# A change to a kernel

A Trainium2 kernel in raw Bass. Each change is traced through the code before it is run; then its result is given, and at the end why.

## The inputs

From the reference program:

~~~python
kernel_name = 'mk_gnn_ffn_d2_gnn_r16_5e4a3f'
~~~

The reference program's inputs, by name, type and shape:

~~~text
x: float32 [3125, 256]
src: int32 [53125]
dst: int32 [53125]
L0_gnn_Wl0: float32 [256, 512]
L0_gnn_bl0: float32 [512]
L0_gnn_Wr0: float32 [256, 512]
L0_gnn_gamma0: float32 [512]
L0_gnn_beta0: float32 [512]
L0_gnn_Wl1: float32 [512, 512]
L0_gnn_bl1: float32 [512]
L0_gnn_Wr1: float32 [512, 512]
L0_gnn_gamma1: float32 [512]
L0_gnn_beta1: float32 [512]
L0_gnn_Wl2: float32 [512, 256]
L0_gnn_bl2: float32 [256]
L0_gnn_Wr2: float32 [512, 256]
L0_gnn_gamma2: float32 [256]
L0_gnn_beta2: float32 [256]
L0_ffn_W_fx: float32 [256, 512]
L0_ffn_b_fx: float32 [512]
L0_ffn_W_x: float32 [256, 512]
L0_ffn_b_x: float32 [512]
L0_ffn_W_slice: float32 [64, 64]
L0_ffn_b_slice: float32 [64]
L0_ffn_W_q: float32 [64, 64]
L0_ffn_W_k: float32 [64, 64]
L0_ffn_W_v: float32 [64, 64]
L0_ffn_W_out: float32 [512, 256]
L0_ffn_b_out: float32 [256]
L0_ffn_temperature: float32 [1, 8, 1, 1]
L1_gnn_W1: float32 [256, 256]
L1_gnn_b1: float32 [256]
L1_gnn_W2: float32 [256, 256]
L1_gnn_b2: float32 [256]
L1_gnn_a: float32 [1]
L1_ffn_Wr: float32 [256, 8]
L1_ffn_br: float32 [8]
L1_ffn_ln_g: float32 [8, 256]
L1_ffn_ln_b: float32 [8, 256]
L1_ffn_W1: float32 [8, 256, 1024]
L1_ffn_b1: float32 [8, 1024]
L1_ffn_W2: float32 [8, 1024, 256]
L1_ffn_b2: float32 [8, 256]
~~~

## The kernel

This version passes the check below. Parts that the changes do not touch are left out, as marked.

~~~python
import concourse.bass as bass
from concourse import mybir
from contextlib import ExitStack, contextmanager
P = 128
N = 3125
EDGES = 53125
F = 256
HID = 512
T = -(-N // P)
TAIL = N - (T - 1) * P
# ... lines 11 to 16 stand in the diff
GE = GQ * P
NG = EC // GQ
LOOK = 4
AROW = T * BC
ASIZE = NB * P * AROW
# ... lines 22 to 24 left out
HEADS, DH, G = 8, 64, 64
EXPERTS, EH = 8, 1024
# ... lines 27 to 31 left out
TR = 4 * P
EK = EH // P
EV = EK + 4
fp32, fp16, i32, u32 = mybir.dt.float32, mybir.dt.float16, mybir.dt.int32, mybir.dt.uint32
# ... lines 36 to 38 left out
        self.eng, self.sem, self.base, self.n, self.turn, self.per = eng, sem, 0, 0, None, 0
# ... lines 40 to 63 left out
def build(nc, x, src, dst, w, out):
    ctx = ExitStack()
    with ctx:
        def sb(name, shape, dt=fp32):
            return ctx.enter_context(nc.sbuf_tensor(name, shape, dt))
        def sem(name):
            return ctx.enter_context(nc.semaphore(name))
        def dram(name, shape, dt):
            return nc.dram_tensor(name, shape, dt, kind="Internal").ap()
        def runs(ap, **k):
            return ap.rearrange("p (a b) -> p a b", **k)
        at_flat = dram("at_counts", (ASIZE + GE, 1), fp16)
        ad_flat = dram("ad_counts", (ASIZE, 1), fp16)
        at = at_flat[0:ASIZE, :].rearrange("(b p r) a -> p b (r a)", b=NB, p=P)
        ad = ad_flat.rearrange("(b p r) a -> p b (r a)", b=NB, p=P)
        key_rows = dram("key_rows", (EC * P,), fp32)
        xn_rows = dram("xn_rows", (T * P, F), fp32)
        x_sum = dram("x_sum", (T * P + TR, F), fp32)
        evec_rows = dram("expert_vectors", (EXPERTS, P, EV), fp32)
        ring = sb("ring", [P, 8192])
        harena = sb("harena", [P, 12864])
        tarena = sb("tarena", [P, 4 * T * P + 2 * T])
        xrows = sb("xrows", [P, T, F])
# ... lines 87 to 95 left out
        ident16 = sb("ident16", [P, P], fp16)
# ... lines 97 to 112 left out
        chunk = [ring[:, :].bitcast(fp16)[:, q * BT * BC:(q + 1) * BT * BC].rearrange("p (s c) -> p s c", s=BT)
# ... lines 114 to 116 left out
        def halves(d):
            return (runs(h16[:, 0:T * d], a=T), runs(h16[:, T * d:2 * T * d], a=T))
        tfeat = tarena[:, 0:4 * T * P].rearrange("p (f n) -> p f n", f=4)
        zeros16 = tarena[:, :].bitcast(fp16)[:, 0:AROW]
# ... lines 121 to 133 stand in the diff
        ecount = ring[:, 7872:7872 + 4 * GQ].rearrange("p (a c) -> p a c", a=4)
        eshift = ring[:, 7904:7904 + 4 * GQ].rearrange("p (a c) -> p a c", a=4)
        eidx = ring[:, 7936:7936 + 4 * GQ].bitcast(i32).rearrange("p (a c) -> p a c", a=4)
        evalue = ring[:, 7968:7968 + 4 * GQ].bitcast(fp16)[:, 0:4 * GQ].rearrange("p (a c) -> p a c", a=4)
# ... lines 138 to 147 left out
        wl2 = wl[:, :].rearrange("p (d f) -> p d f", f=HID)
        wr2 = wr[:, :].rearrange("p (d f) -> p d f", f=HID)
        wr3 = wr[:, 0:1024].rearrange("p (d f) -> p d f", f=F)
        wl3 = wr[:, 1024:2048].rearrange("p (d f) -> p d f", f=F)
# ... lines 152 to 160 left out
        wqkv = harena[0:DH, 8704:8704 + 3 * DH].rearrange("p (k c) -> p k c", k=3)
        bfx = harena[0:1, 8896:8896 + HID]
# ... lines 163 to 165 left out
        bout = harena[:, 9472:9472 + F]
        bias_rep = harena[:, 11848:11848 + HID]
        weight_sum = late[:, 2600:2600 + HID]
        zero_row = harena[0:1, 9728:9728 + HID]
        wout = wl[0:DH, :].rearrange("p (h o) -> p h o", h=HEADS)
        wfx = wr[:, 0:1024].rearrange("p (d c) -> p d c", d=2)
        wconv = [wr[:, 1024 + k * 512:1536 + k * 512].rearrange("p (d c) -> p d c", d=2) for k in range(2)]
        bconv = [late[:, k * F:(k + 1) * F] for k in range(2)]
        slope = late[:, 512:513]
# ... lines 175 to 179 left out
        for k in range(2):
            c0 = k * T * (2 * F + 2)
# ... lines 182 to 185 left out
        wroute = late[:, 600:600 + 2 * EXPERTS].rearrange("p (d e) -> p d e", d=2)
        broute = late[0:1, 616:616 + EXPERTS]
        evec_in = late[0:96, 640:640 + P]
        evec = late[:, 768:768 + 96]
# ... lines 190 to 227 left out
        consts_ready, filled, edges_in, x_in, zero_ready, zeroed, vec_in = map(sem, (
            "consts_ready", "filled", "edges_in", "x_in", "zero_ready", "zeroed", "vec_in"))
        fold_in, fold_pe, fold_dve = map(sem, ("fold_in", "fold_pe", "fold_dve"))
        keyT_psum, keyT_ready, key_ready, key_stored = map(sem, ("keyT_psum", "keyT_ready", "key_ready", "key_stored"))
        krow_in = [sem(f"krow_in{s}") for s in range(LOOK)]
# ... lines 233 to 266 stand in the diff
        def two(ap):
            return ap.rearrange("p (h c) -> p h c", h=2)
        def three_stages(blocks, first, second, third, third_early=False):
# ... lines 270 to 296 left out
        def _(sp):
# ... lines 298 to 314 left out
            sp.wait_ge(scattered, NG * GQ * 16)
            def load_chunks(table, b, done):
                for q in range(NB):
                    sp.wait_ge(chunk_used[q], done)
                    sp.dma_start(chunk_flat[q], table[:, bass.ds(b, 1), q * BT * BC:(q + 1) * BT * BC].rearrange("p o e -> p (o e)")).then_inc(chunk_in[q], 16)
            for l in range(3):
# ... lines 321 to 328 stand in the diff
            for q in range(NB):
                sp.wait_ge(chunk_used[q], FIRST[3] + 4 * NB + 1)
# ... lines 331 to 341 stand in the diff
                sp.dma_start(w1e[s], w["L1_ffn_W1"][e, :, :].rearrange("e (d p) h -> p (e d) h", p=P)).then_inc(w1_in[s], 16)
                sp.dma_start(evc[s], evec_rows[e, :, :].rearrange("e p k -> p (e k)")).then_inc(e_in[s], 16)
                return e
            def load_second(e, s):
                sp.dma_start(w2e[s], w["L1_ffn_W2"][e, :, :].rearrange("e (k p) o -> p (e k) o", p=P)).then_inc(w2e_in[s], 16)
                sp.dma_start(b2e[s], w["L1_ffn_b2"][e, :].rearrange("e o -> (e o)").partition_broadcast(P)).then_inc(w2e_in[s], 16)
# ... lines 348 to 363 left out
        def _(pool):
# ... lines 365 to 394 left out
            with pool.Fori(0, NG // LOOK) as i:
                for s in range(LOOK):
                    pool.wait_ge(idx_ready, LOOK * i + (s + 1))
                    pool.nop(nofuse=True)
                    for q in range(GQ):
                        nc.gpsimd.indirect_dma_start(
                            out=at_flat, out_offset=bass.IndirectOffsetOnAxis(ap=eidx[:, s, q:q + 1], axis=0),
# ... lines 402 to 430 stand in the diff
                    pool.wait_ge(f_sw, b * BT + (i + 1))
# ... lines 432 to 438 stand in the diff
            with pool.Fori(0, NB) as b:
                for i in range(BT):
                    pool.wait_ge(tps, b * BT + (T + i + 1))
                    pool.nop(nofuse=True)
                    nc.gpsimd.tensor_copy(urow[:, i:i + 1, :], rows2[:, bass.ds(b * BT + i, 1), :]).then_inc(rows, 1)
# ... lines 444 to 451 left out
            pool.wait_ge(xn_stored, 16 * NB)
# ... lines 453 to 459 stand in the diff
                    pool.wait_ge(e_tps, c + 1)
                    gather_rows(c + 2)
                pool.wait_ge(e_y, c + 3)
                for i in range(CT):
                    j = c * CT + i
                    nc.gpsimd.indirect_dma_start(out=x_sum, out_offset=bass.IndirectOffsetOnAxis(ap=to_row[:, j:j + 1], axis=0),
                                                 in_=yrow[c % 2][:, i, :], in_offset=None, compute_op=ALU.add).then_inc(y_added, 16)
                pool.wait_ge(y_added, 16 * CT * (c + 1))
                pool.sem_inc(y_used, 1)
        @block.scalar
        def _(act):
            def wait(s, value):
# ... lines 472 to 480 stand in the diff
                act.sem_inc(ent[l][6], 1 if l == 0 else 4)
# ... lines 482 to 489 stand in the diff
            act.dma_start(temp_row, w["L0_ffn_temperature"].rearrange("a h b c -> a (h b c)")).then_inc(fold_in, 16)
            act.dma_start(bsl_row, w["L0_ffn_b_slice"].rearrange("(a g) -> a g", a=1)).then_inc(fold_in, 16)
            act.wait_ge(zero_ready, 1)
            for b in range(NB):
                act.dma_start(at[:, b, :], zeros16).then_inc(zeroed, 16)
            act.dma_start(at_flat[ASIZE:ASIZE + GE, :].rearrange("(p n) a -> p (n a)", p=P), zeros16[:, 0:GE // P]).then_inc(zeroed, 16)
            def ln_sqrt(k):
                wait(ln_var, k)
                nc.scalar.activation(ln_s[:, :], ln_r[:, :], ACT.Sqrt).then_inc(ln_std, 1)
            def bn_sqrt(k, n):
                wait(ln_var, k)
                nc.scalar.activation(bn_k[:, 1, 0:n], bn_k[:, 0, 0:n], ACT.Sqrt).then_inc(ln_std, 1)
# ... lines 502 to 508 stand in the diff
                return bass.ds(b * BC + h * HB, HB)
            def half_relu(l, b, h):
                nfo = DIMS[l][1]
                if not isinstance(b, int) or b > 0:
                    wait(ent[l][5], (b - 1) * (2 * nfo) + ((h + 1) * nfo + 1))
# ... lines 514 to 528 left out
            rows, hi, lo, tps, tcopied, rps, rdone = ent[0]
            hh, _ = halves(F)
            with act.Fori(0, NB) as b:
                for i in range(BT):
                    wait(rows, b * BT + (i + 1))
                    nc.scalar.activation(hh[:, bass.ds(b * BT + i, 1), :], urow[:, i:i + 1, :], ACT.Copy, scale=LN_SCALE).then_inc(hi, 1)
                wait(tps, b + 2)
                wait(rps, b * 4 + 1)
# ... lines 537 to 553 stand in the diff
                hh, _ = halves(HID)
                wait(bn_done, l)
                wait(sc_ready, l)
                def high_rows(b, tiles):
                    for i in tiles:
                        wait(tps, b * BT + (i + 2))
# ... lines 560 to 574 left out
                enter_block(0, False)
# ... lines 576 to 581 stand in the diff
                    nc.scalar.activation(w3norm, ps[:, 7, 200:201], ACT.Sqrt, scale=float(HID)).then_inc(c_norm, 1)
            rows, lo, tps = ent[3]
            wait(bn_done, 3)
            with act.Fori(0, NB) as b:
                wait(tps, b * BT + 1)
# ... lines 587 to 597 left out
            def f_copy(t, i):
                wait(f_tps, t + 1)
                nc.scalar.activation(feat[:, 0:2, i * P:(i + 1) * P], ps[:, 7, 0:F].rearrange("p (f c) -> p f c", f=2), ACT.Copy).then_inc(f_tcp, 1)
            def f_exps(t, i):
                wait(f_sub, t + 2)
                nc.scalar.activation(logit[:, i % 3, :], logit[:, i % 3, :], ACT.Exp).then_inc(f_exp, 1)
            def f_weights(t, i):
# ... lines 605 to 611 stand in the diff
                for i in range(BT):
                    wait(f_rps, b * BT + (i + 1))
                    nc.scalar.activation(feat[:, :, i * P:(i + 1) * P], tfeat[:, :, bass.ds(b * BC + i * P, P)], ACT.Copy).then_inc(f_slot, 1)
            ln_sqrt(6)
            wait(c_sum, 2)
# ... lines 617 to 656 left out
        def _(dve):
# ... lines 658 to 665 left out
            def step(ins):
                o.mark(ins)
                o.settle()
# ... lines 669 to 694 left out
            dve.wait_ge(fold_dve, 3)
            o.mark(V.tensor_tensor(bias_raw.rearrange("p (h g) -> p h g", h=HEADS), ps[0:1, 7, :].rearrange("p (h g) -> p h g", h=HEADS),
                                   bsl_row.unsqueeze(1).to_broadcast([1, HEADS, G]), ALU.add))
            for d in range(2):
                V.tensor_tensor(wxs[:, d, :].rearrange("p (h g) -> p h g", h=HEADS), ps[:, 5 + d, :].rearrange("p (h g) -> p h g", h=HEADS),
                                rtemp.unsqueeze(2).to_broadcast([P, HEADS, G]), ALU.mult).then_inc(fold_dve, 1)
# ... lines 701 to 706 stand in the diff
                o.mark(V.tensor_tensor(mean, st[1], st[4], ALU.add))
# ... lines 708 to 740 left out
            def edges_of(i, first):
                for s in range(LOOK):
                    dve.wait_ge(krow_in[s], 16 * (i + 1) if first else i * 16 + 16)
                    if not first:
                        dve.wait_ge(scattered, i * (LOOK * GQ * 16) + (s + 1 - LOOK) * (GQ * 16))
# ... lines 746 to 752 stand in the diff
                    dve.wait_ge(compared, (s + 1) if first else i * LOOK + (s + 1))
                    step(V.scalar_tensor_tensor(out=eshift[:, s, :], in0=ecount[:, s, :], scalar=float(GE + 1), in1=espare[:, four], op0=ALU.is_ge, op1=ALU.mult))
                    o.mark(V.tensor_scalar(evalue[:, s, :], ecount[:, s, :], float(GE), None, ALU.min))
                    V.tensor_tensor(eidx[:, s, :], eshift[:, s, :], ekey[:, four], ALU.add).then_inc(idx_ready, 1)
            dve.wait_ge(x_in, 32)
# ... lines 758 to 762 left out
            rows, hi, lo, tps, tcopied, rps, rdone = ent[0]
# ... lines 764 to 778 left out
            for l in range(3):
# ... lines 780 to 785 left out
                def aggregated(b, width):
# ... lines 787 to 811 left out
                    for fo in range(nfo):
                        dve.wait_ge(odone, b * nfo + (fo + 2))
                        for h in range(2):
                            c = HB if h == 0 else width
                            o.mark(V.bn_stats(bn_st[:, fo, bass.ds(b * 2 + h, 1), :].rearrange("p a s -> p (a s)"),
                                              tfeat[:, fo, bass.ds(b * BC + h * HB, c)]))
                with o.loop(NB - 1, 2 * nfo + (1 if l == 0 else 0)) as b:
                    aggregated(b, HB)
# ... lines 820 to 826 stand in the diff
                for fo in range(nfo):
                    o.mark(V.bn_aggr(bn_mv[:, fo, :], bn_st[:, fo, :, :].rearrange("p a s -> p (a s)")))
# ... lines 829 to 835 left out
                if l == 0:
                    bn_bound(0)
                    half_scale(1, 4)
# ... lines 839 to 846 stand in the diff
                            t = bass.ds(b * BT + i, 1)
                            V.scalar_tensor_tensor(out=hl[:, t, :], in0=ps[:, i % 4:i % 4 + 1, :], scalar=sc[:, 0:1], in1=hh[:, t, :],
                                                   op0=ALU.mult, op1=ALU.subtract).then_inc(lo, 1)
                elif l == 1:
                    rows, hi, lo, tps, tcopied, rps, rdone = ent[2]
# ... lines 852 to 857 left out
                    with dve.Fori(0, NB) as b:
                        for i in range(BT):
                            dve.wait_ge(hi, b * BT + (i + 2))
                            t = bass.ds(b * BT + i, 1)
                            V.scalar_tensor_tensor(out=hl[:, t, :], in0=ps[:, i % 4:i % 4 + 1, 0:F], scalar=sc[:, 0:1], in1=hh[:, t, :],
# ... lines 863 to 868 stand in the diff
                        V.tensor_tensor(xrows[:, r, :], ps[:, i % 4:i % 4 + 1, 0:F], xrows[:, r, :], ALU.add).then_inc(lo, 1)
# ... lines 870 to 874 left out
            dve.sem_inc(f_sub, 1)
            dve.sem_inc(f_x, 1)
            dve.sem_inc(c_read, BT)
            dve.sem_inc(conv[5], 1)
            dve.sem_inc(r_lgc, 1)
# ... lines 880 to 886 stand in the diff
                normalized(urow[:, i, :], t).then_inc(f_rows, 1)
            def f_shift(t, i):
                s = i % 3
                dve.wait_ge(f_lg, t + 2)
# ... lines 891 to 905 left out
            dve.wait_ge(f_lg, 1)
# ... lines 907 to 910 left out
            o.mark(V.tensor_copy(norm, ps[0:DH, 6, :]))
# ... lines 912 to 918 stand in the diff
                V.tensor_copy(part, ps[0:DH, 1 + k, :]).then_inc(f_dve, 1)
            dve.wait_ge(f_pe, 4)
            lg4 = ps[0:DH, 0, :].rearrange(H8, h=HEADS)
            a4 = att.rearrange(H8, h=HEADS)
            step(V.tensor_reduce(hmax[0:DH, 0, :], lg4, AX.X, ALU.max))
            V.tensor_tensor(a4, lg4, hmax[0:DH, 0, :].unsqueeze(2).to_broadcast([DH, HEADS, G]), ALU.subtract).then_inc(f_dve, 1)
# ... lines 925 to 946 left out
# ... lines 947 to 953 stand in the diff
# ... lines 954 to 1145 left out
        def _(pe):
# ... lines 1147 to 1173 left out
            ins.then_inc(fold_pe, 1)
# ... lines 1175 to 1181 stand in the diff
                            ins = M(ps[:, k + h, 0:HB], wr2[:, d, fo * P:(fo + 1) * P], feat[:, d, h * HB:(h + 1) * HB], start=(d == 0), stop=(d == 1))
                    ins.then_inc(rps, 1)
            def half_products(l, b, h, weights):
# ... lines 1185 to 1192 left out
            def enter_block(l, b, tile_rows, weights):
                rows, _, lo = ent[l][0:3]
                for h, tiles in ((0, (0, 1)), (1, (2, 3, 4))):
                    pe.wait_ge(rows, b * 8 + (4 * h + 4))
                    for i in tiles:
                        pe.wait_ge(lo, b * BT + (2 if i == 4 else 1))
# ... lines 1199 to 1209 stand in the diff
                        ins = nc.tensor.transpose(ps[:, 2 * f + c // 512, c % 512:c % 512 + P], urow[:, i, f * P:(f + 1) * P], ident[:, :])
                ins.then_inc(tps, 1)
                pe.wait_ge(tcopied, b + 2)
                products(b)
            def aggregate(l, b, k, width, at_rows=None):
# ... lines 1215 to 1218 left out
                for q in range(NB):
                    pe.wait_ge(chunk_in[q], n * 16 + 16)
                    order = [(s, f) for s in range(BT) for f in range(2)]
# ... lines 1222 to 1231 stand in the diff
                                for j in range(BT):
                                    for h in range(2):
                                        ins = M(ps[:, 4 + h, 0:HB], ones16[:, :], chunk[q][:, j, h * HB:(h + 1) * HB],
# ... lines 1235 to 1246 left out
            def mean_products(l, b, nfi, nfo):
                mean, ops, odone = agg[l]
# ... lines 1249 to 1255 stand in the diff
                    for h in range(2):
                        for d in range(nfi):
                            ins = M(ps[:, k + h, 0:HB], wl2[:, d, fo * P:(fo + 1) * P], feat[:, d, h * HB:(h + 1) * HB],
# ... lines 1259 to 1264 left out
                M(ps[:, 7, P:P + 1], ones[0:1, :], sc1[:, 2:3], start=True, stop=True).then_inc(sc_all, 1)
# ... lines 1266 to 1279 stand in the diff
                    ins = nc.tensor.transpose(ps[:, i % 4, f * P:(f + 1) * P], feat[:, f, i * P:(i + 1) * P], ident[:, :])
                ins.then_inc(ent[1][3], 1)
            with pe.Fori(0, NB) as b:
# ... lines 1283 to 1295 stand in the diff
            half_scale(2)
# ... lines 1297 to 1307 left out
            rows, lo, tps = ent[3]
# ... lines 1309 to 1316 left out
            pe.sem_inc(f_used, BT)
            pe.sem_inc(f_rps, BT)
# ... lines 1319 to 1325 stand in the diff
            M(ps[:, 0, :], ones[0:1, :], slice_bias[:, :], start=True, stop=True).then_inc(f_lg, 1)
            def f_turn(t, i):
                pe.wait_ge(f_rows, t + 1)
                pe.wait_ge(f_tcp, t + 1)
# ... lines 1330 to 1338 left out
            def f_tokens(t, i):
# ... lines 1340 to 1345 left out
                ins.then_inc(f_used, 1)
            three_stages(pe.Fori(1, NB), f_turn, f_logits, f_tokens)
            for k in range(2):
                M(ps[:, 4 + k, :], zero_row[:, 0:P], zero_row, start=False, stop=True)
            pe.wait_ge(f_sum, T + 1)
# ... lines 1351 to 1388 stand in the diff
                    pe.wait_ge(f_x, b * BT + (2 if i == 4 else 1))
# ... lines 1390 to 1392 left out
            def turned(b, i, rows, tps, tcp, base=0):
# ... lines 1394 to 1398 left out
            def conv_rows(k):
                rows, tps, tcp, xps, _, lo = conv
# ... lines 1401 to 1431 left out
            for c in range(4):
# ... lines 1433 to 1435 left out
                    pe.wait_ge(conv[5], (c // 2 + 1) * T + 1)
# ... lines 1437 to 1443 stand in the diff
                        pe.wait_ge(r_rows, t0 + (i + 1))
# ... lines 1445 to 1448 left out
                    if i >= 1:
# ... lines 1450 to 1453 left out
                        logits = ps[:, 7, j * EXPERTS:(j + 1) * EXPERTS]
# ... lines 1455 to 1509 left out
_INS = ["x", "src", "dst"]
def kernel(**inputs):
# ... lines 1512 to 1517 left out
    for name, value in inputs.items():
        a = _np.ascontiguousarray(value)
        arrays[name] = a
        aps[name] = nc.dram_tensor(name, a.shape, _mybir.dt.from_np(a.dtype), kind="ExternalInput").ap()
    out = nc.dram_tensor("out", (N, F), _mybir.dt.float32, kind="ExternalOutput").ap()
    weights = {k: v for k, v in aps.items() if k not in _INS}
# ... lines 1524 to 1526 left out
~~~

## The check

Each version is built for the chip and then run in the instruction-level simulator with its race detector on. The run must end, and the outputs must be finite and agree with the reference within bounds. A version can fail by a data race, a semaphore race, a deadlock, NaN or inf, wrong values, a read of memory that it has not written, or a refusal by the build. The simulator fills memory that was never written with NaN and refuses most reads of bytes that still belong to an earlier tile. The race detector takes semaphore waits and drains, with what follows from them, as order. Queue order serves between TensorE's matmuls and transposes, except in the row-tile case below; on another engine it does not order a compute instruction's write after an earlier compute instruction's read, whatever the distance. It also counts as data races, when nothing orders them, two engines on one PSUM bank and 32-partition quadrant, reads included; two matmuls from different row tiles of one tiling mode into one bank and quadrant; and two Pool instructions in which different Q7 cores both read or both write the same 16 partitions, the cores being counted from each operand's start partition. A wait on an engine's compute instruction covers its earlier compute instructions. Most reads of SBUF or PSUM bytes last written under another tensor's name are refused, padding included.

## Change 1, to the kernel above

~~~diff
--- before.py
+++ after.py
@@ -11,6 +11,8 @@
 BT = 5
 NB = T // BT
 BC = BT * P
+TURNS = 3
+XT = -(-TURNS * BT * BC // (2 * 256))
 HB = BC // 2
 EC = -(-EDGES // P)
 GQ = 8
@@ -121,13 +123,15 @@
         deginv = late[:, :]
         ps = ctx.enter_context(nc.psum_tensor("ps", [P, 8, 512], fp32))
         ps16 = ps[:, :, :].bitcast(fp16)
-        astore = [harena[:, 6432 + s * 1600:6432 + (s + 1) * 1600].bitcast(fp16).rearrange("p (i c) -> p i c", i=BT) for s in range(2)]
+        turned_rows16 = xrows[:, :, :].rearrange("p t c -> p (t c)").bitcast(fp16)
+        turned = [runs(turned_rows16[:, s * BT * BC:(s + 1) * BT * BC], a=BT) for s in range(TURNS)]
         eint = harena[:, 6432:6432 + 3 * EC].bitcast(i32).rearrange("p (a c) -> p a c", a=3)
         eflt = harena[:, 7680:7680 + 4 * EC].rearrange("p (a c) -> p a c", a=4)
         keyT = harena[0:EC // GQ, 9344:9344 + GE]
         ekey = ring[:, 0:EC]
         espare = ring[:, EC:2 * EC]
         eweight = ring[:, 832:832 + 2 * GE - P]
+        weight_ps = ps[:, 4:8, :].rearrange("p k c -> p (k c)")[:, 0:2 * GE - P]
         krow = ring[:, 2752:2752 + LOOK * GE].rearrange("p (a c) -> p a c", a=LOOK)
         ejunk = [late[:, q * GE // 2:(q + 1) * GE // 2].bitcast(fp16) for q in range(6)] + [
             ring[:, 6848 + q * GE // 2:6848 + (q + 1) * GE // 2].bitcast(fp16) for q in range(GQ - 6)]
@@ -233,34 +237,34 @@
         compared, idx_ready, scattered = map(sem, ("compared", "idx_ready", "scattered"))
         chunk_in = [sem(f"chunk_in{q}") for q in range(NB)]
         chunk_used = [sem(f"chunk_used{q}") for q in range(NB)]
-        wr_in, wl_in, wr1_in, wl1_in, w2_in = map(sem, ("wr_in", "wl_in", "wr1_in", "wl1_in", "w2_in"))
+        w0_in, w12_in = sem("first_weights_in"), sem("layer_weights_in")
         dve_order, pool_order = sem("dve_order"), sem("pool_order")
         ln_var, ln_std, bn_done = map(sem, ("ln_var", "ln_std", "bn_done"))
         sc_col, sc_row, sc_pow, sc_all, sc_ready = map(sem, ("scale_columns", "scale_across", "scale_power", "scale_spread", "scale_ready"))
-        ad_ps, ad_sb = sem("ad_transposed"), sem("ad_copied")
-        ad_out = [sem(f"ad_stored{s}") for s in range(2)]
+        ad_turned = [sem(f"ad_turned{s}") for s in range(TURNS)]
+        ad_out = [sem(f"ad_stored{s}") for s in range(TURNS)]
         def fresh(tag, *names):
             return [sem(f"{tag}_{n}") for n in names]
         ent = [fresh(f"in{l}", "rows", "hi", "lo", "tps", "tcopied", "rps", "rdone") for l in range(3)] + [fresh("in3", "rows", "lo", "tps")]
         agg = [fresh(f"agg{l}", "mean", "ops", "odone") for l in range(3)]
         deg, degdone = fresh("agg0", "deg", "degdone")
         first_summed = sem("first_features_summed")
-        ffn_w, conv_w, moe_w = sem("ffn_weights_in"), sem("conv_weights_in"), sem("moe_weights_in")
-        f_zero, f_rows, f_tps, f_tcp, f_lg, f_sub, f_exp, f_sw, f_used, f_swc = fresh(
-            "ffn", "zeros", "rows", "transposed", "copied", "logits", "shifted", "exps", "weights", "weights_used", "weightsT_copied")
+        late_w = sem("late_weights_in")
+        f_rows, f_tps, f_tcp, f_lg, f_sub, f_exp, f_sw, f_used, f_swc = fresh(
+            "ffn", "rows", "transposed", "copied", "logits", "shifted", "exps", "weights", "weights_used", "weightsT_copied")
         f_pe, f_dve, f_act, f_bias, f_sum, f_slot, f_rps, f_x = fresh("ffn", "pe", "dve", "act", "bias_added", "weights_summed", "slots_filled", "out_rows", "x")
         conv = fresh("conv_entry", "rows", "transposed", "copied", "products", "hi", "lo")
         c_bank, c_ones, c_square, c_norm, c_sum, c_deg, c_hi, c_read, c_h, c_x = fresh(
             "conv", "bank_summed", "ones", "squares", "norms", "squares_summed", "degrees", "hi", "sums_read", "hidden", "x")
         r_rows, r_tps, r_tcp, r_lg, r_lgc = fresh("route", "rows", "transposed", "copied", "logits", "logits_copied")
         r_dve, r_pe, r_act, r_const, r_hot = fresh("route", "dve", "pe", "act", "numbers", "one_hots")
-        e_vec_out, e_xn, xn_stored, r_rank = fresh("expert", "vectors_stored", "rows", "rows_stored", "ranks")
+        e_xn, xn_stored, r_rank = fresh("expert", "rows", "rows_stored", "ranks")
         row_in = [sem(f"chunk_rows_in{s}") for s in range(2)]
         e_in = [sem(f"chunk_vectors_in{s}") for s in range(2)]
         w1_in = [sem(f"expert_W1_in{s}") for s in range(2)]
         w2e_in = [sem(f"expert_W2_in{s}") for s in range(2)]
         e_tps, e_xe, e_hps, e_gelu, e_yps, e_b, e_y = fresh("expert", "transposed", "inputs", "hidden", "gelus", "outputs", "biased", "rows_out")
-        x_base, y_added, y_used, out_stored = fresh("moe", "x_stored", "rows_added", "rows_used", "out_stored")
+        moe_stored, y_added, y_used, out_stored = fresh("moe", "stored", "rows_added", "rows_used", "out_stored")
         block = ctx.enter_context(nc.Block())
         def nodes(b):
             return bass.ds(b * BC, BC)
@@ -321,8 +325,9 @@
                 with sp.Fori(0, NB) as b:
                     for k in range(PASSES[l]):
                         load_chunks(at, b, b * PASSES[l] + (FIRST[l] + k + 1))
-            for s, n in ((0, 3), (1, 2)):
-                sp.wait_ge(ad_out[s], 16 * (n * NB + 1))
+            for s in range(TURNS):
+                sp.wait_ge(ad_out[s], 16 * len(range(s, NB * NB, TURNS)))
+            sp.dma_start(xrows[:, 0:XT, :], x[0:XT * P, :].rearrange("(t p) d -> p t d", p=P)).then_inc(x_in, 16)
             for c in range(4):
                 with sp.Fori(0, NB) as b:
                     load_chunks(at if c % 2 == 0 else ad, b, b + (FIRST[3] + c * NB + 1))
@@ -331,11 +336,11 @@
             sp.wait_ge(r_act, 2)
             for k0, k1, c0 in ((0, EK, 0), (EK, EK + 2, 64), (EK + 2, EV, 80)):
                 sp.dma_start(evec_rows[:, :, k0:k1].rearrange("e p k -> p e k"),
-                             evec[:, c0:c0 + EXPERTS * (k1 - k0)].rearrange("p (e k) -> p e k", e=EXPERTS), allow_slow_non_contiguous=True).then_inc(e_vec_out, 16)
-            sp.wait_ge(e_vec_out, 16 * 3)
+                             evec[:, c0:c0 + EXPERTS * (k1 - k0)].rearrange("p (e k) -> p e k", e=EXPERTS), allow_slow_non_contiguous=True).then_inc(moe_stored, 16)
+            sp.wait_ge(moe_stored, 16 * 3)
             sp.wait_ge(c_x, NB)
-            sp.dma_start(x_sum[0:T * P, :].rearrange("(t p) d -> p t d", p=P), xrows[:, :, :]).then_inc(x_base, 16)
-            sp.dma_start(x_sum[T * P:, :].rearrange("(t p) d -> p t d", p=P), xrows[:, 0:TR // P, :]).then_inc(x_base, 16)
+            sp.dma_start(x_sum[0:T * P, :].rearrange("(t p) d -> p t d", p=P), xrows[:, :, :]).then_inc(moe_stored, 16)
+            sp.dma_start(x_sum[T * P:, :].rearrange("(t p) d -> p t d", p=P), xrows[:, 0:TR // P, :]).then_inc(moe_stored, 16)
             sp.wait_ge(r_dve, 2)
             def load_rows(c, s):
                 e = bass.ds(sp.value_load(ids[:, bass.ds(c, 1)], min_val=0, max_val=EXPERTS - 1), 1)
@@ -402,29 +407,29 @@
                             in_=evalue[:, s, q:q + 1], in_offset=None, compute_op=ALU.add).then_inc(scattered, 16)
                     pool.wait_ge(scattered, i * (LOOK * GQ * 16) + (s + 1) * (GQ * 16))
             pool.wait_ge(ent[0][5], NB * 4 + 1)
-            pool.dma_start(wr2, w["L0_gnn_Wr1"].rearrange("(d p) f -> p d f", p=P)).then_inc(wr1_in, 16)
+            pool.dma_start(wr2, w["L0_gnn_Wr1"].rearrange("(d p) f -> p d f", p=P)).then_inc(w12_in, 16)
             pool.wait_ge(agg[0][1], NB * 4 + 1)
-            pool.dma_start(wl2, w["L0_gnn_Wl1"].rearrange("(d p) f -> p d f", p=P)).then_inc(wl1_in, 16)
+            pool.dma_start(wl2, w["L0_gnn_Wl1"].rearrange("(d p) f -> p d f", p=P)).then_inc(w12_in, 16)
             pool.wait_ge(ent[1][5], NB * 8 + 1)
-            pool.dma_start(wr3, w["L0_gnn_Wr2"].rearrange("(d p) f -> p d f", p=P)).then_inc(w2_in, 16)
-            pool.dma_start(wl3, w["L0_gnn_Wl2"].rearrange("(d p) f -> p d f", p=P)).then_inc(w2_in, 16)
+            pool.dma_start(wr3, w["L0_gnn_Wr2"].rearrange("(d p) f -> p d f", p=P)).then_inc(w12_in, 16)
+            pool.dma_start(wl3, w["L0_gnn_Wl2"].rearrange("(d p) f -> p d f", p=P)).then_inc(w12_in, 16)
             pool.wait_ge(chunk_used[NB - 1], FIRST[3] + 1)
             pool.wait_ge(agg[2][0], 2 * NB + 2)
-            pool.dma_start(wout, w["L0_ffn_W_out"].rearrange("(h c) o -> c h o", c=DH)).then_inc(ffn_w, 16)
-            pool.dma_start(wfx, w["L0_ffn_W_fx"].rearrange("(d p) f -> p d f", p=P)).then_inc(ffn_w, 16)
+            pool.dma_start(wout, w["L0_ffn_W_out"].rearrange("(h c) o -> c h o", c=DH)).then_inc(late_w, 16)
+            pool.dma_start(wfx, w["L0_ffn_W_fx"].rearrange("(d p) f -> p d f", p=P)).then_inc(late_w, 16)
             for k, name in enumerate("qkv"):
-                pool.dma_start(wqkv[:, k, :], w[f"L0_ffn_W_{name}"]).then_inc(ffn_w, 16)
-            pool.dma_start(bfx, w["L0_ffn_b_fx"].rearrange("(a c) -> a c", a=1)).then_inc(ffn_w, 16)
-            pool.dma_start(bout, w["L0_ffn_b_out"].partition_broadcast(P)).then_inc(ffn_w, 16)
+                pool.dma_start(wqkv[:, k, :], w[f"L0_ffn_W_{name}"]).then_inc(late_w, 16)
+            pool.dma_start(bfx, w["L0_ffn_b_fx"].rearrange("(a c) -> a c", a=1)).then_inc(late_w, 16)
+            pool.dma_start(bout, w["L0_ffn_b_out"].partition_broadcast(P)).then_inc(late_w, 16)
             for k in range(2):
-                pool.dma_start(wconv[k], w[f"L1_gnn_W{k + 1}"].rearrange("(d p) f -> p d f", p=P)).then_inc(conv_w, 16)
-                pool.dma_start(bconv[k], w[f"L1_gnn_b{k + 1}"].partition_broadcast(P)).then_inc(conv_w, 16)
-            pool.dma_start(slope, w["L1_gnn_a"].partition_broadcast(P)).then_inc(conv_w, 16)
-            pool.dma_start(wroute, w["L1_ffn_Wr"].rearrange("(d p) e -> p d e", p=P)).then_inc(moe_w, 16)
-            pool.dma_start(broute, w["L1_ffn_br"].rearrange("(a e) -> a e", a=1)).then_inc(moe_w, 16)
-            pool.dma_start(evec_in[0:64, :], w["L1_ffn_b1"].rearrange("e (k p) -> (e k) p", p=P)).then_inc(moe_w, 16)
-            pool.dma_start(evec_in[64:80, :], w["L1_ffn_ln_g"].rearrange("e (d p) -> (e d) p", p=P)).then_inc(moe_w, 16)
-            pool.dma_start(evec_in[80:96, :], w["L1_ffn_ln_b"].rearrange("e (d p) -> (e d) p", p=P)).then_inc(moe_w, 16)
+                pool.dma_start(wconv[k], w[f"L1_gnn_W{k + 1}"].rearrange("(d p) f -> p d f", p=P)).then_inc(late_w, 16)
+                pool.dma_start(bconv[k], w[f"L1_gnn_b{k + 1}"].partition_broadcast(P)).then_inc(late_w, 16)
+            pool.dma_start(slope, w["L1_gnn_a"].partition_broadcast(P)).then_inc(late_w, 16)
+            pool.dma_start(wroute, w["L1_ffn_Wr"].rearrange("(d p) e -> p d e", p=P)).then_inc(late_w, 16)
+            pool.dma_start(broute, w["L1_ffn_br"].rearrange("(a e) -> a e", a=1)).then_inc(late_w, 16)
+            pool.dma_start(evec_in[0:64, :], w["L1_ffn_b1"].rearrange("e (k p) -> (e k) p", p=P)).then_inc(late_w, 16)
+            pool.dma_start(evec_in[64:80, :], w["L1_ffn_ln_g"].rearrange("e (d p) -> (e d) p", p=P)).then_inc(late_w, 16)
+            pool.dma_start(evec_in[80:96, :], w["L1_ffn_ln_b"].rearrange("e (d p) -> (e d) p", p=P)).then_inc(late_w, 16)
             nc.gpsimd.memset(weight_sum, 0.0).then_inc(f_sum, 1)
             with pool.Fori(0, NB) as b:
                 for i in range(BT):
@@ -432,7 +437,7 @@
                     pool.wait_ge(f_sum, b * BT + (i + 1))
                     pool.nop(nofuse=True)
                     nc.gpsimd.tensor_tensor(weight_sum, weight_sum, sweight[:, i % 3, :], ALU.add).then_inc(f_sum, 1)
-            pool.wait_ge(ffn_w, 16 * 7)
+            pool.wait_ge(late_w, 16 * 17)
             nc.gpsimd.tensor_tensor(xrows[:, :, :], xrows[:, :, :], bout.unsqueeze(1).to_broadcast([P, T, F]), ALU.add).then_inc(f_bias, 1)
             rows, tps = conv[0:2]
             pool.wait_ge(c_h, NB)
@@ -453,7 +458,7 @@
             pool.wait_ge(r_dve, 3)
             gather_rows(0)
             gather_rows(1)
-            pool.wait_ge(x_base, 32)
+            pool.wait_ge(moe_stored, 16 * 5)
             pool.wait_ge(r_dve, 4)
             for c in range(CHUNKS):
                 if c + 2 < CHUNKS:
@@ -472,9 +477,6 @@
                 act.wait_ge(s, value)
                 if not isinstance(value, int):
                     act.nop(nofuse=True)
-            act.sem_inc(ad_out[0], 16)
-            act.sem_inc(ad_out[1], 16)
-            act.sem_inc(ad_sb, 1)
             for l in range(3):
                 act.sem_inc(ent[l][1], 1)
                 act.sem_inc(ent[l][4], 1)
@@ -482,8 +484,8 @@
             for l in range(3):
                 for k, name in enumerate(("bl", "gamma", "beta")):
                     act.dma_start(vec[l][:, k, 0:DIMS[l][1]], w[f"L0_gnn_{name}{l}"].rearrange("(f p) -> p f", p=P), allow_slow_non_contiguous=True).then_inc(vec_in, 16)
-            act.dma_start(wr2[:, 0:2, :], w["L0_gnn_Wr0"].rearrange("(d p) f -> p d f", p=P)).then_inc(wr_in, 16)
-            act.dma_start(wl2[:, 0:2, :], w["L0_gnn_Wl0"].rearrange("(d p) f -> p d f", p=P)).then_inc(wl_in, 16)
+            act.dma_start(wr2[:, 0:2, :], w["L0_gnn_Wr0"].rearrange("(d p) f -> p d f", p=P)).then_inc(w0_in, 16)
+            act.dma_start(wl2[:, 0:2, :], w["L0_gnn_Wl0"].rearrange("(d p) f -> p d f", p=P)).then_inc(w0_in, 16)
             act.dma_start(wx_in, w["L0_ffn_W_x"].rearrange("(d p) f -> p d f", p=P)).then_inc(fold_in, 16)
             act.dma_start(wsl, w["L0_ffn_W_slice"]).then_inc(fold_in, 16)
             act.dma_start(bxT, w["L0_ffn_b_x"].rearrange("(h c) -> c h", c=DH), allow_slow_non_contiguous=True).then_inc(fold_in, 16)
@@ -502,7 +504,7 @@
             def products_done(b, fo):
                 rps, rdone = ent[0][5:7]
                 wait(rps, b * 4 + (fo + 2))
-                k = 4 + 2 * (fo % 2)
+                k = 2 * (fo % 2)
                 nc.scalar.activation(two(tfeat[:, fo, nodes(b)]), ps[:, k:k + 2, 0:HB],
                                      ACT.Identity, bias=vec[0][:, 0, fo:fo + 1]).then_inc(rdone, 1)
             def half_nodes(b, h):
@@ -537,17 +539,23 @@
                 nc.scalar.activation(feat[:, 0:2, :], ps[:, 0:4, :].rearrange("p (f k) c -> p f (k c)", f=2)[:, :, 0:BC], ACT.Copy).then_inc(tcopied, 1)
                 for fo in range(4):
                     products_done(b, fo)
-            with act.Fori(0, NB) as b:
-                for q in range(NB):
-                    store, s = astore[q % 2], q % 2
-                    wait(ad_out[s], b * (16 * (3 - s)) + 16 * (q // 2 + 1))
-                    for i in range(BT):
-                        n = q * BT + i
-                        wait(ad_ps, b * (NB * BT) + (n + 1))
-                        nc.scalar.activation(store[:, i, :], ps16[:, 6 + n % 2, 0:BC], ACT.Copy).then_inc(ad_sb, 1)
-                    wait(ad_sb, b * (NB * BT) + ((q + 1) * BT + 1))
-                    act.dma_start(ad[:, q, bass.ds(b * (BT * BC), BT * BC)], store.rearrange("p i c -> p (i c)")).then_inc(ad_out[s], 16)
             bn_sqrt(2, 4)
+            def store_turned(n):
+                sb_, db, s = n // NB, n % NB, n % TURNS
+                wait(ad_turned[s], 16 * BT * (n // TURNS + 1))
+                act.dma_start(ad[:, sb_, db * BT * BC:(db + 1) * BT * BC], turned[s].rearrange("p i c -> p (i c)")).then_inc(ad_out[s], 16)
+            def turn_adjacency(first, end):
+                for n in range(first, end):
+                    sb_, db, s = n // NB, n % NB, n % TURNS
+                    if n >= TURNS:
+                        wait(ad_out[s], 16 * (n // TURNS))
+                    for j in range(BT):
+                        t = sb_ * BT + j
+                        act.dma_start_transpose(turned[s][:, :, j * P:(j + 1) * P], at[:, db, t * BC:(t + 1) * BC]).then_inc(ad_turned[s], 16)
+                    if n >= 1:
+                        store_turned(n - 1)
+                if end == NB * NB:
+                    store_turned(end - 1)
             for l in (1, 2):
                 rows, hi, lo, tps, tcopied, rps, rdone = ent[l]
                 nfo = DIMS[l][1]
@@ -576,6 +584,8 @@
                 with act.Fori(1, NB - 1) as b:
                     enter_block(b, False)
                 enter_block(NB - 1, True)
+                if l == 1:
+                    turn_adjacency(0, NB * NB)
                 bn_sqrt(2 + l, nfo)
                 if l == 1:
                     wait(c_sum, 1)
@@ -605,7 +615,7 @@
                 wait(f_used, t + (BT + 1))
                 nc.scalar.activation(tfeat[:, :, bass.ds(t * P, P)], ps[:, 2 + i % 2, :].rearrange("p (k c) -> p k c", k=4), ACT.Copy).then_inc(f_swc, 1)
             three_stages(act.Fori(1, NB), f_copy, f_exps, f_weights)
-            wait(f_dve, 6)
+            wait(f_dve, 7)
             nc.scalar.activation(att, att, ACT.Exp, scale=DH ** -0.5).then_inc(f_act, 1)
             wait(f_swc, T + 2)
             with act.Fori(0, NB) as b:
@@ -701,6 +711,8 @@
             o.settle()
             o.mark(V.tensor_tensor(slice_bias[:, :].rearrange("p (h g) -> p h g", h=HEADS), bias_raw.rearrange("p (h g) -> p h g", h=HEADS),
                                    rtemp[0:1, :].unsqueeze(2).to_broadcast([1, HEADS, G]), ALU.mult))
+            dve.wait_ge(fold_dve, 5)
+            step(V.tensor_copy(weight_ps, eweight))
             def norm_variance(tiles):
                 st = [ln_st[:, tiles, j] for j in range(6)]
                 mean, var = ln_mv[:, tiles, 0], ln_mv[:, tiles, 1]
@@ -746,7 +758,7 @@
                     g = i * LOOK + s
                     for q in range(GQ):
                         key1 = ekey[:, g * GQ + q:g * GQ + q + 1] if first else ekey[:, bass.ds(i * (LOOK * GQ) + s * GQ + q, 1)]
-                        ins = V.scalar_tensor_tensor(out=ejunk[q], in0=krow[:, s, :], scalar=key1, in1=eweight[:, GE - P - q * P:2 * GE - P - q * P],
+                        ins = V.scalar_tensor_tensor(out=ejunk[q], in0=krow[:, s, :], scalar=key1, in1=weight_ps[:, GE - P - q * P:2 * GE - P - q * P],
                                                      op0=ALU.is_equal, op1=ALU.mult, accum_out=ecount[:, s, q:q + 1])
                     ins.then_inc(compared, 1)
                     four = slice(g * GQ, g * GQ + GQ) if first else bass.ds(i * (LOOK * GQ) + s * GQ, GQ)
@@ -820,7 +832,7 @@
                 aggregated(NB - 1, N - (NB - 1) * BC - HB)
                 o.settle()
                 if l == 1:
-                    dve.wait_ge(w2_in, 32)
+                    dve.wait_ge(w12_in, 16 * 4)
                     V.scalar_tensor_tensor(out=feat[:, :, :].rearrange("p a b -> p (a b)")[:, 0:1024], in0=wr[:, 1024:2048], scalar=1.0, in1=wr[:, 1024:2048],
                                            op0=ALU.mult, op1=ALU.mult, accum_out=w3square).then_inc(c_square, 1)
                     dve.wait_ge(c_square, 1)
@@ -839,8 +851,6 @@
                     rows, hi, lo, tps, tcopied, rps, rdone = ent[1]
                     hh, hl = halves(HID)
                     dve.wait_ge(sc_ready, 1)
-                    for k, n in ((0, 3), (1, 2)):
-                        dve.wait_ge(ad_out[k], 16 * (n * NB + 1))
                     with dve.Fori(0, NB) as b:
                         for i in range(BT):
                             dve.wait_ge(hi, b * BT + (i + 2))
@@ -863,6 +873,7 @@
                                                    op0=ALU.mult, op1=ALU.subtract).then_inc(lo, 1)
                 else:
                     rows, lo, tps = ent[3]
+                    dve.wait_ge(x_in, 48)
                     def add_gnn(t, i):
                         dve.wait_ge(tps, t + 2)
                         r = bass.ds(t, 1)
@@ -880,7 +891,7 @@
             dve.sem_inc(e_y, 2)
             dve.wait_ge(ent[3][1], T + 1)
             dve.wait_ge(chunk_used[NB - 1], FIRST[3] + 1)
-            V.memset(zero_row, 0.0).then_inc(f_zero, 1)
+            V.memset(zero_row, 0.0).then_inc(f_dve, 1)
             layernorm_stats(5)
             def f_normal(t, i):
                 dve.wait_ge(f_used, t + 1)
@@ -912,7 +923,7 @@
             step(V.tensor_scalar(rnorm, ps[0:DH, 6, :], 1e-5, None, ALU.add))
             V.reciprocal(rnorm, rnorm).then_inc(f_dve, 1)
             dve.wait_ge(f_pe, 2)
-            dve.wait_ge(f_dve, 1)
+            dve.wait_ge(f_dve, 2)
             V.tensor_tensor(slT, ps[0:DH, 0, :], rnorm, ALU.mult).then_inc(f_dve, 1)
             dve.wait_ge(f_pe, 3)
             for k, part in enumerate((qT, kT, vS)):
@@ -947,7 +958,7 @@
             layernorm_stats(6)
             for hh, _ in conv_halves:
                 V.memset(hh[:, :, F:F + 2], 1.0).then_inc(c_ones, 1)
-            dve.wait_ge(conv_w, 16 * 5)
+            dve.wait_ge(late_w, 16 * 17)
             for k in range(2):
                 V.scalar_tensor_tensor(out=late[:, 1024:1536], in0=wr[:, 1024 + k * 512:1536 + k * 512], scalar=1.0, in1=wr[:, 1024 + k * 512:1536 + k * 512],
                                        op0=ALU.mult, op1=ALU.mult, accum_out=wsquare[:, k:k + 1]).then_inc(c_square, 1)
@@ -1175,7 +1186,7 @@
             def products(b):
                 rps, rdone = ent[0][5:7]
                 for fo in range(4):
-                    k = 4 + 2 * (fo % 2)
+                    k = 2 * (fo % 2)
                     pe.wait_ge(rdone, b * 4 + (fo if fo >= 2 else 1))
                     for h in range(2):
                         for d in range(2):
@@ -1199,11 +1210,11 @@
                         tile_rows(i)
                     half_products(l, b, h, weights)
             rows, hi, lo, tps, tcopied, rps, rdone = ent[0]
-            pe.wait_ge(wr_in, 16)
+            pe.wait_ge(w0_in, 32)
             pe.wait_ge(fold_dve, 5)
             with pe.Fori(0, NB) as b:
                 pe.wait_ge(rows, b * BT + BT)
-                pe.wait_ge(tcopied, b + 1)
+                pe.wait_ge(ent[0][6], b * 4 + 1)
                 for i in range(BT):
                     for f in range(2):
                         c = i * P
@@ -1222,10 +1233,6 @@
                     for s, f in (sorted(order, key=lambda sf: sf[1]) if q in (0, NB - 1) else order):
                         t = q * BT + s
                         if l == 0 and f == 0:
-                            pe.wait_ge(ad_sb, b * (NB * BT) + (t if t >= 2 else 1))
-                            for j in range(BT):
-                                ins = nc.tensor.transpose(ps16[:, 6 + t % 2, j * P:(j + 1) * P], chunk[q][:, j, s * P:(s + 1) * P], ident16[:, :])
-                            ins.then_inc(ad_ps, 1)
                             if t == 0:
                                 pe.wait_ge(degdone, b + 1)
                             if s == 0:
@@ -1249,7 +1256,6 @@
                 pe.wait_ge(mean, (b + 1) * (2 * PASSES[l]) + 2)
                 if l == 0:
                     pe.wait_ge(degdone, b + 2)
-                    pe.wait_ge(ad_sb, (b + 1) * (NB * BT) + 1)
                 for fo in range(nfo):
                     pe.wait_ge(odone, b * nfo + (fo if fo >= 2 else 1))
                     k = 4 + 2 * (fo % 2)
@@ -1266,14 +1272,14 @@
             pe.wait_ge(ent[0][1], T + 1)
             pe.wait_ge(ent[0][2], T + 1)
             pe.wait_ge(ent[0][6], NB * 4 + 1)
-            pe.wait_ge(wl_in, 16)
+            pe.wait_ge(w0_in, 32)
             with pe.Fori(0, NB) as b:
                 aggregate(0, b, 0, F)
                 mean_products(0, b, 2, 4)
             pe.wait_ge(agg[0][2], NB * 4 + 1)
             half_scale(1)
             rows, hi, lo, tps, tcopied, rps, rdone = ent[1]
-            pe.wait_ge(wr1_in, 16)
+            pe.wait_ge(w12_in, 16)
             pe.wait_ge(sc_ready, 1)
             def turned_rows(i):
                 for f in range(4):
@@ -1283,13 +1289,13 @@
                 enter_block(1, b, turned_rows, wr2)
             pe.wait_ge(lo, T + 1)
             pe.wait_ge(rdone, NB * 8 + 4)
-            pe.wait_ge(wl1_in, 16)
+            pe.wait_ge(w12_in, 16 * 2)
             with pe.Fori(0, NB) as b:
                 aggregate(1, b, 0, HID)
                 aggregate(1, b, 1, HID)
                 mean_products(1, b, 4, 4)
             rows, hi, lo, tps, tcopied, rps, rdone = ent[2]
-            pe.wait_ge(w2_in, 32)
+            pe.wait_ge(w12_in, 16 * 4)
             pe.wait_ge(agg[1][2], NB * 4 + 1)
             pe.wait_ge(c_square, 1)
             M(ps[:, 7, 200:201], ones[:, :], w3square, start=True, stop=True).then_inc(c_sum, 1)
@@ -1319,7 +1325,7 @@
             pe.sem_inc(conv[1], BT)
             pe.sem_inc(r_tps, BT)
             pe.sem_inc(e_yps, 2)
-            pe.wait_ge(f_zero, 1)
+            pe.wait_ge(f_dve, 1)
             pe.wait_ge(lo, T + 1)
             for k in range(2):
                 M(ps[:, 4 + k, :], zero_row[:, 0:P], zero_row, start=True, stop=False)
@@ -1351,38 +1357,38 @@
             M(ps[0:DH, 6, :], ones[:, 0:DH], weight_sum, start=True, stop=True).then_inc(f_pe, 1)
             def head(h):
                 return slice(h * G, (h + 1) * G)
-            pe.wait_ge(ffn_w, 16 * 7)
-            pe.wait_ge(f_dve, 1)
+            pe.wait_ge(late_w, 16 * 17)
+            pe.wait_ge(f_dve, 2)
             pe.wait_ge(f_swc, T + 2)
             for h in range(HEADS):
                 for d in range(2):
                     M(ps[0:DH, 0, head(h)], wfx[:, d, head(h)], tokT[:, d, head(h)], start=(d == 0), stop=False)
                 ins = M(ps[0:DH, 0, head(h)], bfx[:, head(h)], norm[0:1, head(h)], start=False, stop=True)
             ins.then_inc(f_pe, 1)
-            pe.wait_ge(f_dve, 2)
+            pe.wait_ge(f_dve, 3)
             for k in range(2):
                 M(ps[0:DH, 1 + k, :], wqkv[:, k, :], slT, start=True, stop=True)
             for h in range(HEADS):
                 ins = M(ps[0:DH, 3, head(h)], slT[:, head(h)], wqkv[:, 2, :], start=True, stop=True)
             ins.then_inc(f_pe, 1)
-            pe.wait_ge(f_dve, 5)
+            pe.wait_ge(f_dve, 6)
             for h in range(HEADS):
                 ins = M(ps[0:DH, 0, head(h)], qT[:, head(h)], kT[:, head(h)], start=True, stop=True)
             ins.then_inc(f_pe, 1)
-            pe.wait_ge(f_dve, 7)
+            pe.wait_ge(f_dve, 8)
             for h in range(HEADS):
                 ins = nc.tensor.transpose(ps[0:DH, 1, head(h)], att[:, head(h)], ident[0:DH, 0:DH])
             ins.then_inc(f_pe, 1)
-            pe.wait_ge(f_dve, 8)
+            pe.wait_ge(f_dve, 9)
             for h in range(HEADS):
                 ins = M(ps[0:DH, 2, head(h)], vS[:, head(h)], attT[:, head(h)], start=True, stop=True)
             ins.then_inc(f_pe, 1)
-            pe.wait_ge(f_dve, 9)
+            pe.wait_ge(f_dve, 10)
             for h in range(HEADS):
                 c = (h // 2) * F
                 ins = M(ps[:, 3 + 2 * (h % 2) + c // 512, c % 512:c % 512 + F], outT[:, (h // 2) * P:(h // 2 + 1) * P], wout[:, h, :], start=True, stop=True)
             ins.then_inc(f_pe, 1)
-            pe.wait_ge(f_dve, 11)
+            pe.wait_ge(f_dve, 12)
             with pe.Fori(0, NB) as b:
                 for i in range(BT):
                     pe.wait_ge(f_slot, b * BT + (i + 1))
@@ -1437,7 +1443,7 @@
                 if c < 3:
                     with pe.Fori(0, NB) as b:
                         conv_sums(b, c)
-            pe.wait_ge(moe_w, 16 * 5)
+            pe.wait_ge(late_w, 16 * 17)
             def route(t0, n):
                 for i in range(BT + 1):
                     if i < BT:
~~~

### Trace

Step 1. Hunks in order.
- Constants: `TURNS = 3`, `XT = 19`.
- Views: `astore` (harena) goes; `turned` is three fp16 slots over `xrows`; `weight_ps` is 1920 fp32 columns over PSUM banks 4 to 7.
- Semaphores: `wr_in`/`wl_in` become `w0_in`; `wr1_in`/`wl1_in`/`w2_in` become `w12_in`; `ffn_w`/`conv_w`/`moe_w` become `late_w`; `f_zero` folds into `f_dve`; `e_vec_out`/`x_base` become `moe_stored`; `ad_turned` is new.
- SP: waits on three `ad_out`, reloads 19 tiles of x, uses `moe_stored`.
- Pool: renamed increments and waits.
- ACT: pre-increments removed, product banks 4..7 become 0..3, the adjacency store moves to DMA transposes in layer 1.
- DVE: copy into `weight_ps`, compares read it, `ad_out` waits go, `x_in` 48 added, `f_dve` counts shift.
- PE: product banks, `rdone` wait, adjacency transposes removed, renamed waits.

Step 2. Adjacency indices. Old: slot row s, column j*128+c held `chunk[q][c, j, s*128+p]`, that is at[c, b, (q*5+j)*640 + s*128 + p], stored at ad[:, q, b*3200..]. New: `dma_start_transpose(turned[s][:, :, j*P:(j+1)*P], at[:, db, t*BC:(t+1)*BC])` with t = sb_*5+j gives turned[p, i, j*128+c] = at[c, db, t*640 + i*128 + p], stored at ad[:, sb_, db*3200..]. With q = sb_ and b = db the contents agree. Dtype is fp16, destination is SBUF, issue is from ACT, and 128 partitions is a multiple of 16, which satisfies the transpose rules of the Trainium skill's DMA page. All are on one ACT stream. Whether the builder takes a 3-D destination is not on the printed lines.

Step 3. Slots. n=0,1,2 fill slots 0,1,2; n=3 waits `ad_out[0]` 16; store 0 was issued at n=1. `store_turned(0)` waits `ad_turned[0]` 80, all five transposes. n=12: slot 0, waits `ad_out[0]` 64, the four stores 0,3,6,9, the last issued at n=10. n=24: slot 0, waits 128, stores 0..21. Final `store_turned(24)` waits 16*5*9 = 720. A slot's next round starts only after its store lands, so no count mixes rounds.

Step 4. Does the reload cover what was overwritten? Three slots are 9600 fp16 = 4800 fp32 = 18.75 tiles of 256; 19 tiles are reloaded, rows 0..2431 < 3125. SP waits 144, 128, 128 on the three `ad_out`: 9, 8, 8 stores. Then `x_in` goes to 48 and DVE waits 48 before `add_gnn`. The earlier wait of 32 is far upstream of the third increment. Closed. Is `at` finished before the transposes read it? SP loads chunks only after `scattered`, and layer 0 aggregation precedes layer 1 entry. Closed.

Step 5. `weight_ps`. DVE waits `fold_dve` 5, so its reads of banks 5 and 6 are complete; bank 7's read is followed by `o.settle()`. Writes are fp32. In the compare, `krow` is SBUF and only in1 is PSUM, so the one-PSUM-input rule of the PSUM page holds. PE meanwhile uses `k = 2 * (fo % 2)`, banks 0 to 3, and transposes into `2 * f + c // 512`, also 0 to 3. PE enters banks 4.. in `aggregate` after `chunk_in`, which follows `scattered`, hence the compares. The bank of `keyT_psum` is in left-out lines.

Step 6. Entry banks 0 to 3. Block b's transposes wait `ent[0][6]` at b*4+1: with one pre-increment, all four evacuations of each earlier block. b=0 needs 1; b=2 needs 9; b=4 needs 17. Products wait `tcopied` b+2, after ACT read the transposes. fo=2 waits b*4+2, fo=0's evacuation. ACT reads the same banks. No collision opens.

Step 7. `f_dve`. The memset of `zero_row` is increment 1, from DVE before the rest; `rnorm` becomes 2, and PE's waits 1,2,5,7,8,9,11 become 2,3,6,8,9,10,12; ACT 6 becomes 7. Printed values are consistent; lines 925 to 946 are not printed.

Step 8. Merged DMA semaphores whose waits ask for the full total: `w0_in` 32 of 32; `late_w` 272 = 7+5+5 DMAs. `moe_stored`: SP waits 48 before issuing the next two, and Pool waits 80. All sound.

Step 9. `w12_in` has partial waits. Pool runs:
`pool.wait_ge(ent[0][5], NB * 4 + 1)`, Wr1 DMA +16;
`pool.wait_ge(agg[0][1], NB * 4 + 1)`, Wl1 DMA +16;
`pool.wait_ge(ent[1][5], NB * 8 + 1)`, two DMAs +32.
PE waits `pe.wait_ge(w12_in, 16)` before reading `wr2`, 32 before `wl2`, 64 later. Can Wl1's increments meet the wait of 16? Wl1's issue depends on `agg[0][1]`, which PE raises in `mean_products(0, ...)`. That code is reached with only `w0_in`, `ent[0]`, chunk and degree waits. No instruction there waits on `w12_in`, and Pool does not either. PE reaches its wait of 16 after that, so at that point Wr1 and Wl1 may both be in flight.

Step 10. Could their common queue save it? The Trainium skill's DMA page says the opposite: a DMA's 16 is a sum over engines, two DMAs in flight on one semaphore let a lower threshold pass early, and same-queue DMAs are not ordered in completion. So a mix of both DMAs' increments can satisfy 16 while `wr2` is still arriving. Before the change `wr1_in` had a single producer.

Step 11. The wait of 32 has the same shape. The third issue needs `ent[1][5]` at 41, from PE's layer 1 row products; PE then waits `rdone` and `w12_in` 32. Nothing makes Wl1 land before Wr2's DMA is issued, so Wr2's increments can fill the count. The total wait of 64 is sound. In simulated time the weights probably land far earlier, so values likely stay right; the ordering is still missing.

Step 12. Weighing. The transposed adjacency over `xrows`, the PSUM weights and the bank move all close on printed lines. What remains open is `w12_in`: two different DMAs' increments can meet the wait of 16, and again at 32. It does not depend on values. A data race on `wr2` follows from the same gap, but the semaphore itself is met first. The forecast is a semaphore race, with some chance that the detector treats Pool-queue completions as ordered.

Verdict before the run: it fails with a semaphore race (chance of passing: 24 in 100).

### Result

The version failed with a semaphore race.

~~~text
SemaphoreRace: PE (I-7617) waits for semaphore $132 layer_weights_in >= 16, which can be met by Pool (I-733) (incremented it to 16) and also by Pool (I-735) (incremented it to 32): on hardware the wait may pass after either.
~~~

## Trying a fix

Step 9 found it: $132 `layer_weights_in` is `w12_in`, I-7617 the PE wait of 16, I-733 the Wr1 DMA and I-735 likely the Wl1 DMA. Step 11 shows the slip at 32. Here Pool can wait for Wr1 before issuing Wl1, and for both before issuing the last two loads, which keeps the merged semaphore.

~~~diff
--- before.py
+++ after.py
@@ -410,6 +410,8 @@
             pool.dma_start(wr2, w["L0_gnn_Wr1"].rearrange("(d p) f -> p d f", p=P)).then_inc(w12_in, 16)
             pool.wait_ge(agg[0][1], NB * 4 + 1)
+            pool.wait_ge(w12_in, 16)
             pool.dma_start(wl2, w["L0_gnn_Wl1"].rearrange("(d p) f -> p d f", p=P)).then_inc(w12_in, 16)
             pool.wait_ge(ent[1][5], NB * 8 + 1)
+            pool.wait_ge(w12_in, 16 * 2)
             pool.dma_start(wr3, w["L0_gnn_Wr2"].rearrange("(d p) f -> p d f", p=P)).then_inc(w12_in, 16)
             pool.dma_start(wl3, w["L0_gnn_Wl2"].rearrange("(d p) f -> p d f", p=P)).then_inc(w12_in, 16)
~~~

The Wl1 increments now follow the 16 of Wr1, and the last two loads follow the full 32, so each partial PE wait has one possible meaning. Neither Pool wait depends on a later event, so no cycle of waits opens. No count changes. The remaining risk is a fault that the first message hid, in the transposes over `xrows` or the PSUM weights beside left-out lines. Chance of passing: 82 in 100.

The patched version passed the check.

The run confirms that the two Pool waits together satisfy the check; it did not test either alone, and the patched version was not run on a chip. The patch cures the fault: Wl1 is now issued only after Wr1 has landed, and the last pair only after both have landed. The two loads of the last pair are still in flight together, which is safe because no wait asks for a count between 32 and 64. It keeps the merged semaphore and gives up having Wr1 and Wl1, or Wl1 and the last pair, in flight together. A semaphore per partial wait would also do.

## Why change 1 failed

The rule stands in the Trainium skill's DMA page: a DMA's 16 is up to sixteen engine completions, two DMAs in flight on one semaphore let a lower threshold pass early, and one queue does not order completions. Before the change `wr1_in` and `wl1_in` each had a single producer.

On a chip PE could read `wr2` before it has landed; the page reports stale reads from such sharing. Not run here.

The trace in hindsight. The forecast was right, by the true cause. Steps 9 and 10 decided it: two producers for the wait of 16, and no completion order on the queue. Recounted: 19 reload tiles, 9, 8 and 8 stores, 720, 272 and 80 all hold. One sentence of step 9 is too narrow: on the way PE also waits on `fold_dve`, `mean` and `odone`, but none of these waits for `w12_in` in layer 0, so its conclusion stands. Step 2 left the builder's acceptance of the 3-D transpose destination open; the patched version, which keeps that line, settles it for build and simulator. Steps 5 and 7 rested partly on left-out lines, the bank of `keyT_psum` and the middle `f_dve` increments; the same pass settles both there. The weakness in step 11, the wait of 32, was not reported by the first run; in the patched version Pool waits for 32 before it issues the last two loads.

To carry over. When DMA semaphores are merged, check each wait below the merged total: it holds only if the later DMAs are issued after something that waited for the earlier ones to land. Waits for the full total, such as `late_w` at 272, are sound.
